# A change to a kernel

A Trainium2 kernel in raw Bass. Each change is traced through the code before it is run; then its result is given, and at the end why.

## The inputs

The reference program's inputs, by name, type and shape:

~~~text
L0_attn_x: float32 [8, 512, 128]
L0_attn_Wq: float32 [128, 128]
L0_attn_bq: float32 [128]
L0_attn_Wk: float32 [128, 128]
L0_attn_bk: float32 [128]
L0_attn_Wv: float32 [128, 128]
L0_attn_bv: float32 [128]
L0_attn_Wp: float32 [128, 128]
L0_attn_bp: float32 [128]
L0_attn_lambda_q1: float32 [8, 1, 8]
L0_attn_lambda_k1: float32 [8, 1, 8]
L0_attn_lambda_q2: float32 [8, 1, 8]
L0_attn_lambda_k2: float32 [8, 1, 8]
L0_ffn_router_weight: float32 [8, 128]
L0_ffn_ff_pre_act_weight: float32 [8, 512, 128]
L0_ffn_gate_weight: float32 [8, 512, 128]
L0_ffn_ff_post_act_weight: float32 [8, 128, 512]
L1_attn_W_K: float32 [16, 64, 128]
L1_attn_W_Q: float32 [16, 64, 128]
L1_attn_W_V: float32 [16, 64, 128]
L1_attn_W_O: float32 [128, 1024]
L1_ffn_router_w: float32 [128, 8]
L1_ffn_router_bias: float32 []
L1_ffn_gate_w: float32 [8, 128, 64]
L1_ffn_up_w: float32 [8, 128, 64]
L1_ffn_down_w: float32 [8, 64, 128]
L1_ffn_s_gate_w: float32 [128, 256]
L1_ffn_s_up_w: float32 [128, 256]
L1_ffn_s_down_w: float32 [256, 128]
~~~

## The kernel

This version passes the check below. Parts that the changes do not touch are left out, as marked.

~~~python
from collections import Counter
import numpy as np
import concourse.bass as bass
from concourse import mybir
from concourse.alu_op_type import AluOpType as ALU
F32 = mybir.dt.float32
F32R = mybir.dt.float32r
BF16 = mybir.dt.bfloat16
I32 = mybir.dt.int32
U32 = mybir.dt.uint32
ACT = mybir.ActivationFunctionType
AX = mybir.AxisListType
NB = 8
NT = 32
E = 8
CAP = 1280
LIST = (3584, 512)
CH = (256, 128)
# ... lines 19 to 24 stand in the diff
NEG = -1e10
NG = 4 * NB
AR1_AT = 16512
# ... lines 28 to 40 left out
    def wait_ge(self, sem, value):
        if value > self.seen.get(sem.name, 0):
            self.e.wait_ge(sem, value)
            self.seen[sem.name] = value
# ... lines 45 to 52 left out
    def inc(self, *mark):
        assert self.marks[self.n] == mark, (self.sem.name, self.marks[self.n], mark)
        self.n += 1
        return self.sem, self.step
    def at(self, *mark):
        return self.sem, self.value[mark]
class Chain:
# ... lines 60 to 62 left out
    def inc(self):
        self.n += 1
        return self.sem, 1
    def last(self):
        return self.sem, self.n
class Load:
    def __init__(self, nc, name):
        self.sem = nc.alloc_semaphore(name)
        self.n = 0
    def inc(self):
        self.n += 1
        return self.sem, 16
    def at(self, n):
        return self.sem, 16 * n
def schedule():
    units = []
    def add(kind, *key):
        units.append((kind, key))
# ... lines 81 to 89 left out
    def route(b):
        add("ln", "r", b)
        yield
        add("apply", "r", b)
        yield
        add("rturn", b)
        yield
        add("logits", "r", b)
        yield
        add("likely", "r", b)
        add("top", "r", b)
        yield
        add("chosen", "r", b)
        add("ahead", b)
        yield
        yield
        add("place", b)
        yield
        add("rows_at", b)
        yield
# ... lines 110 to 133 stand in the diff
            add("parts", Gr + 2)
        if b + 1 < NB:
            for m, when in enumerate((0, 1, 2, 2, 3, 3, 4, 5)):
                if when == at:
                    add("stack", b + 1, m)
        if n < NB:
            if at in (0, 2):
                add("ln2", "p", n, at // 2)
            if at in (4, 5):
                add("scale", "p", n, at - 4)
            if at == 12:
                add("bias_x", n)
            if at in (14, 15):
                add("low", "qk"[at - 14], n)
# ... lines 148 to 175 stand in the diff
    for unit in (("ln", "p", 0), ("ones_of_v",), ("apply", "p", 0), ("ln", "p", 1), ("turn", 0), ("apply", "p", 1),
                 ("q", 0), ("low", "q", 0), ("k", 0), ("low", "k", 0), ("turn", 1)):
        add(*unit)
    for m in range(8):
# ... lines 180 to 186 left out
    for n, more in enumerate(([("k", 1)], [("low", "k", 1)], [("v", 1), ("zero", 1)], [])):
# ... lines 188 to 202 left out
    for Gr in range(NG):
        b, g = Gr // 4, Gr % 4
        for kb in range(4):
# ... lines 206 to 222 left out
            behind(b, 4 * g + kb)
            if Gr == 0 and kb == 1:
# ... lines 225 to 236 stand in the diff
    half = [0]
    def last_batch():
        add("fin", NG - 1)
        yield
        yield from project(NB - 1)
    def qk_weights():
        for a in range(4):
            add("wqk", a)
            yield
    def capacity():
        add("weigh")
        yield
        while half[0] == 0:
            yield
        for bit in BITS:
            add("try", bit)
            yield
            add("spread", bit)
            yield
            add("hit", bit)
        add("over")
        yield
        add("spread", "more")
        yield
        add("more")
        yield
        add("tied")
        yield
        add("keep")
        yield
        for n in range(2):
            add("back", n)
            yield
        add("share")
        yield
# ... lines 272 to 291 left out
    def begin():
# ... lines 293 to 295 left out
            add("heads", 0, 0, a)
            yield
# ... lines 298 to 304 stand in the diff
    for p in range(NP_):
        if p == NCH[0] + 2:
            for x in side:
                pass
            side = begin()
        add("hidden", p, 0)
        add("hidden", p, 1)
        half[0] = 0
        next(side, None)
# ... lines 314 to 317 left out
        half[0] = 1
# ... lines 319 to 338 left out
        for late, to in ((0, b + 1), (16, b)):
# ... lines 340 to 440 left out
def program(nc, T, out):
# ... lines 442 to 446 left out
    PE, DVE, ACTE, POOL, SP = (Engine(e) for e in (nc.tensor, nc.vector, nc.scalar, nc.gpsimd, nc.sync))
    V, S, G, M, Q = nc.vector, nc.scalar, nc.gpsimd, nc.tensor, nc.sync
    def sb(name, shape, dt=F32):
        return nc.alloc_sbuf_tensor(name, shape, dt)
# ... lines 451 to 467 left out
    onesf = sb("onesf", [128, 128])
# ... lines 469 to 481 left out
               for i in range(2)]
    bank = [nc.alloc_psum_tensor(f"bank{i}", [128, 512], F32) for i in range(4)]
# ... lines 484 to 492 stand in the diff
    ewm, eg, eq, epos, etmp = (re_[:, n] for n in range(5))
# ... lines 494 to 500 stand in the diff
    sidx = [sb(f"sidx{n}", [128, NT], U32) for n in range(2)]
    idx = [sb(f"idx{n}", [128, NT], U32) for n in range(2)]
    widx = [sb(f"widx{h}", [128, NCH[h]], U32) for h in range(2)]
    ridx = [sb(f"ridx{h}", [128, NCH[h] * CH[h] // 128], U32) for h in range(2)]
    segm = sb("segm", [128, 256])
    xsT = sb("xsT", [128, 512])
    zrow = sb("zrow", [128, 512])
    wv1, wo1 = sb("wv1", [128, 1024]), sb("wo1", [128, 8, 128])
    gw1, uw1, dw1 = sb("gw1", [128, 768]), sb("uw1", [128, 768]), sb("dw1", [128, 6, 128])
    rt1, rb1 = sb("rt1", [128, E]), sb("rb1", [128, 1])
    nm1, den1, rd1 = (sb(n, [128, 8]) for n in ("nm1", "den1", "rd1"))
    xT4 = sb("xT4", [128, 4096])
    rows_in = [dram(f"rows_in{h}", [E * LIST[h], 128]) for h in range(2)]
# ... lines 514 to 570 left out
    c_pe, c_dve, c_act, c_pool = (Chain(nc, n) for n in ("own_pe", "own_dve", "own_act", "own_pool"))
    BY_ACT = ("turn", "shift", "at", "rturn", "place", "turn1", "rturn1")
    BY_DVE = ("q", "k", "v", "lam", "fin", "op", "logits", "table", "hit", "more", "tied", "heads", "op1", "down")
# ... lines 574 to 585 left out
        elif kind in BY_ACT or kind in BY_DVE:
            misc_uses.append((kind, *key))
    s_full = Signal(nc, "misc_full", misc_uses)
    s_mact = Signal(nc, "misc_by_act", [m for m in misc_uses if m[0] in BY_ACT or m[0] == "turn4"
                                        or (m[0] == "v1" and m[3] == 1)])
    s_mdve = Signal(nc, "misc_by_dve", [m for m in misc_uses if m[0] in BY_DVE or (m[0] == "v1" and m[3] == 0)])
    misc_before = dict(zip(misc_uses[1:], misc_uses))
    def misc_free(*use):
        if use not in misc_before:
            return s_full.sem, 0
        was = misc_before[use]
        return (s_mact if was in s_mact.value else s_mdve).at(*was)
    s_id = Signal(nc, "consts", [(n,) for n in ("zero_id", "ones", "half", "identf", "zrow", "mask0",
# ... lines 599 to 627 left out
    s_sum = Signal(nc, "sums", of("ahead"))
# ... lines 629 to 632 left out
    s_tab = Signal(nc, "table", of("table"))
# ... lines 634 to 667 left out
    s_t4a = Signal(nc, "gate_turned_taken", of("turn4"))
    a_x = [Load(nc, f"a_x{b}") for b in range(NB)]
    a_w0, a_rt, a_cst, a_w1, a_wqk, a_zr = (Load(nc, f"a_{n}") for n in ("w0", "rt", "cst", "w1", "wqk", "zr"))
    a_zq, a_st0 = Load(nc, "a_zq"), Load(nc, "a_st_first")
    a_dq, a_dk, a_dm, a_st, a_ones, a_ms, a_eo = (
        [Load(nc, f"a_{n}{i}") for i in range(2)] for n in ("dq", "dk", "dm", "st", "ones", "ms", "eo"))
    a_zero = [Load(nc, f"a_zero{b}") for b in range(NB)]
    a_sc = [Load(nc, f"a_sc{i}") for i in range(3)]
    a_wx, a_xe, a_ga = ([Load(nc, f"a_{n}{i}") for i in range(NWS)] for n in ("wx", "xe", "ga"))
    a_out = [Load(nc, f"a_out{b}") for b in range(NB)]
    def sc_ring(b):
# ... lines 679 to 684 stand in the diff
        b = Gr // 4
        return a_st0.at(8) if Gr == 0 else a_st[b % 2].at(8 * (b // 2 + 1))
# ... lines 687 to 693 left out
    xn_users = [(XN[k[1]], k[2]) for k in of("apply", "scale") if k[1] in XN and (k[0] == "apply" or k[3] == 0)]
# ... lines 695 to 710 left out
    def sync_program():
        def load(sem, dst, src):
            Q.dma_start(dst, src).then_inc(*sem.inc())
        def begin():
# ... lines 715 to 720 left out
        def late(n):
            if n == 0:
                SP.wait_ge(*stacked(0))
                SP.wait_ge(*stacked(1))
# ... lines 725 to 733 left out
        def qk_weights(a):
            if a == 0:
                SP.wait_ge(*low_done("k", NB - 1))
            elif a == 1:
                SP.wait_ge(*s_full.at("fin", NG - 1))
            else:
                SP.wait_ge(*s_full.at("at", NB - 4 + a))
            load(a_wqk, wqk[a], T["wqk1"][a])
        def q_rows(b):
            i = b % 2
            if b >= 2:
                SP.wait_ge(*stacked(4 * b - 5))
            SP.wait_ge(*s_hi.at("q", b))
            Q.dma_start(dq[i][:, 0:8, :], qkp[0][:, 0, :]).then_inc(*a_dq[i].inc())
            SP.wait_ge(*low_done("q", b))
            Q.dma_start(dq[i][:, 8:16, :], qkp[0][:, 1, :]).then_inc(*a_dq[i].inc())
        def k_rows(b):
# ... lines 751 to 753 left out
            if b >= 2:
                SP.wait_ge(*stacked(4 * b - 5))
            SP.wait_ge(*s_hi.at("k", b))
            for a in (0, 2):
                Q.dma_start(dk[i][:, 8 * a:8 * a + 8, :], qkp[1][:, 0, :]).then_inc(*a_dk[i].inc())
            SP.wait_ge(*low_done("k", b))
            Q.dma_start(dk[i][:, 8:16, :], qkp[1][:, 1, :]).then_inc(*a_dk[i].inc())
        def shift(Gr):
            i = Gr % 2
            SP.wait_ge(*s_mact.at("shift", Gr))
            if Gr >= 2:
                SP.wait_ge(*a_ms[i].at(2 * (Gr // 2)))
            Q.dma_start(dm[i], mT[i]).then_inc(*a_dm[i].inc())
        def clear(b, half):
            SP.wait_ge(*s_id.at("zrow"))
            h, at = (1, 0) if b == NB - 1 else (0, 512 * b)
            rows = rows_in[h].rearrange("(e n) d -> e n d", e=E)[4 * half:4 * half + 4, at:at + 512, :]
            Q.dma_start(rows.rearrange("e (p r) d -> p e (r d)", p=128),
                        zrow[:, None, :].broadcast_to([128, 4, 512])).then_inc(*a_zero[b].inc())
        def outward(p):
            i, (h, n) = p % 2, PASSES[p]
            w = CH[h]
            SP.wait_ge(*s_eo.at(p))
            Q.dma_start(rows_out[h][w * n:w * n + w, :].rearrange("(t p) d -> p t d", p=128),
                        eo[i][:, 0:w].rearrange("p (t d) -> p t d", d=128)).then_inc(*a_eo[i].inc())
        def down(t):
            if t % 4 == 3:
                b = t // 4
                SP.wait_ge(*s_mdve.at("down", t))
                Q.dma_start(oview[:, B4(b), :], x[:, B4(b), :]).then_inc(*a_out[b].inc())
        begin()
        mine = {"late": late, "q": q_rows, "k": k_rows, "shift": shift, "clear": clear,
                "outward": outward, "wqk": qk_weights, "down": down}
        for kind, key in order:
            if kind in mine:
                mine[kind](*key)
        for b in range(NB):
            SP.wait_ge(*a_out[b].at(1))
    def tensor_program():
        def turned(src, use):
            PE.wait_ge(*misc_free(*use))
            PE.wait_ge(*s_id.at("identf"))
            for t, s in enumerate(src[:, 128 * t:128 * t + 128] for t in range(4)):
                ins = M.transpose(misc[:, 128 * t:128 * t + 128].bitcast(F32R), s, identr[:, :])
            ins.then_inc(*s_full.inc(*use))
# ... lines 799 to 801 left out
        def q_rows(b):
            PE.wait_ge(*s_mact.at("turn", b))
            PE.wait_ge(*a_w0.at(4))
            PE.wait_ge(*misc_free("q", b))
            M.matmul(misc[:, :], w0[:, 0, :], xnT[b % 2][:, :], start=True, stop=True).then_inc(*s_full.inc("q", b))
        def k_rows(b):
            if b == 0:
                M.matmul(bank[0][:, :], w0[:, 1, :], xnT[0][:, :], start=True, stop=True).then_inc(*s_k0.inc(0))
                return
            PE.wait_ge(*misc_free("k", b))
            M.matmul(misc[:, :], w0[:, 1, :], xnT[b % 2][:, :], start=True, stop=True).then_inc(*s_full.inc("k", b))
        def v_rows(b):
            i = b % 2
            PE.wait_ge(*misc_free("v", b))
# ... lines 816 to 819 left out
        def lam_():
            PE.wait_ge(*s_nlv.at("dve"))
            PE.wait_ge(*s_id.at("ones"))
            PE.wait_ge(*misc_free("lam"))
            M.matmul(misc[:, 0:1], onesf[0:8, :], lamw[:, 23:24], start=True, stop=True).then_inc(*s_full.inc("lam"))
        def scores(Gr, c):
            b, i, qb, a = Gr // 4, 2 * (Gr % 4) + c // 8, c % 8 // 2, c % 2
            n, rows = s_sc.no[Gr, c], slice(64 * a, 64 * a + 64)
# ... lines 828 to 833 left out
        def shift(Gr):
            i = Gr % 2
            PE.wait_ge(*s_mp.at(Gr))
            PE.wait_ge(*misc_free("shift", Gr))
            PE.wait_ge(*s_id.at("identf"))
            M.transpose(misc[0:32, 0:128].bitcast(F32R), mp[i][:, :, :].rearrange("p q c -> p (q c)").bitcast(F32R),
                        identr[:, :]).then_inc(*s_full.inc("shift", Gr))
        def exp_(Gr, kb, j):
            b, i, a = Gr // 4, 2 * (Gr % 4) + j // 2, j % 2
            n, rows = s_st.no[Gr, kb, j], slice(64 * a, 64 * a + 64)
# ... lines 844 to 851 left out
        def pv(Gr, kb, j):
            b, g = Gr // 4, Gr % 4
            PE.wait_ge(*s_mdve.at("v", b))
# ... lines 855 to 862 left out
        def at(b):
            PE.wait_ge(*s_diff.at(b))
            turned(att_r[b % 2], ("at", b))
        def op(b):
            PE.wait_ge(*s_mact.at("at", b))
            PE.wait_ge(*misc_free("op", b))
# ... lines 869 to 872 left out
        def rturn(b):
            PE.wait_ge(*normed("r", b))
            turned(xs_r[b % 2], ("rturn", b))
        def logits(stage, b):
            if stage == "r":
                PE.wait_ge(*s_mact.at("rturn", b))
# ... lines 879 to 884 left out
            PE.wait_ge(*misc_free("logits", stage, b))
            for t in range(4):
                ins = M.matmul(misc[:, 8 * t:8 * t + 8], xT[:, 128 * t:128 * t + 128], w[:, :], start=True, stop=True)
            ins.then_inc(*s_full.inc("logits", stage, b))
        def place(b):
            h = int(b == NB - 1)
            ahead = rsum[:, 4 * b + h:4 * b + h + 4, :]
            PE.wait_ge(*s_sum.at(b))
            PE.wait_ge(*s_sel.at("r", b))
            PE.wait_ge(*s_id.at("ustrict"))
            PE.wait_ge(*misc_free("place", b))
# ... lines 896 to 906 stand in the diff
            if p:
                PE.wait_ge(*s_xeT.at(p - 1))
            else:
                PE.wait_ge(*s_oT.at(NG - 1))
            for t in range(w // 128):
                ins = M.transpose(row_bank[:, 128 * t:128 * t + 128].bitcast(F32R), xe_r[p % NWS][:, t, :],
                                  identr[:, :])
            ins.then_inc(*s_xet.inc(p))
        def hidden(p, f):
            W, w = wx[p % NWS], CH[PASSES[p][0]]
# ... lines 917 to 927 left out
        def outward(p):
# ... lines 929 to 936 left out
            for t in range(w // 128):
                for f in range(4):
                    ins = M.matmul(po[i][:, 128 * t:128 * t + 128], hT[i][f][:, 128 * t:128 * t + 128], W[:, f, :],
                                   start=(f == 0), stop=(f == 3))
# ... lines 941 to 947 stand in the diff
                PE.wait_ge(*s_try.at(what))
            PE.wait_ge(*misc_free(*use))
            M.matmul(misc[:, 0:src.shape[-1]], onesf[:, :], src, start=True, stop=True).then_inc(*s_full.inc(*use))
        def tied():
            af = eq.rearrange("p e t -> p (e t)")
            PE.wait_ge(*s_tied.at("eq"))
            PE.wait_ge(*misc_free("tied"))
            M.matmul(misc[:, 0:256], ustrict[:, :], af, start=True, stop=True)
            M.matmul(misc[:, 256:512], onesf[:, :], af, start=True, stop=True).then_inc(*s_full.inc("tied"))
# ... lines 957 to 959 left out
        def v1_(b, t, n):
# ... lines 961 to 963 left out
            if b == 0 and n:
# ... lines 965 to 968 left out
                M.matmul(bank[2][:, :], lhs, rhs, start=True, stop=True).then_inc(*s_b2.inc(b, t, n))
            else:
                PE.wait_ge(*misc_free("v1", b, t, n))
                M.matmul(misc[:, :], lhs, rhs, start=True, stop=True).then_inc(*s_full.inc("v1", b, t, n))
        def heads(b, r, a):
# ... lines 974 to 984 left out
            PE.wait_ge(*misc_free("heads", b, r, a))
            M.matmul(misc[:, :], wqk[2 * a + r // 4][:, 128 * k:128 * k + 128], xnT[b % 2][:, :], start=True,
                     stop=True).then_inc(*s_full.inc("heads", b, r, a))
        def scores1(u):
            b, r, qb = UNITS[u]
            s, w, i = u % 2, 128 * (qb + 1), (8 * b + r) % 2
            if u % 4 == 0:
                PE.wait_ge(*s_mdve.at("heads", b, r, 0))
# ... lines 993 to 997 left out
            for a in range(2):
                head = slice(64 * a, 64 * a + 64)
                M.matmul(pS[s][:, 512 * a:512 * a + w], yT[i][0][head, 128 * qb:128 * qb + 128],
                         yT[i][1][head, 0:w], start=True, stop=True).then_inc(*s_s1.inc(u, a))
# ... lines 1002 to 1088 left out
        mine = {"turn": turn, "q": q_rows, "k": k_rows, "v": v_rows, "lam": lam_, "scores": scores, "shift": shift,
# ... lines 1090 to 1099 left out
    def scalar_program():
# ... lines 1101 to 1105 left out
        def q_rows(b):
# ... lines 1107 to 1111 left out
        def k_rows(b):
# ... lines 1113 to 1126 left out
        def scale(stage, b, half):
# ... lines 1128 to 1136 left out
            for t in (2 * half, 2 * half + 1):
                ins = S.activation(dst[:, t, :], x[:, 4 * b + t, :], ACT.Identity, bias=nm[:, t:t + 1],
                                   scale=rstd[:, t:t + 1])
# ... lines 1140 to 1153 left out
        def shift(Gr):
# ... lines 1155 to 1168 left out
        def at(b):
            ACTE.wait_ge(*s_full.at("at", b))
            if b:
                ACTE.wait_ge(*s_full.at("op", b - 1))
            S.copy(aT[:, :], misc[:, :]).then_inc(*s_mact.inc("at", b))
        def rturn(b):
# ... lines 1175 to 1178 left out
        def logits(stage, b):
            ACTE.wait_ge(*s_mdve.at("logits", stage, b))
            S.activation(rd[:, B4(b), :], rd[:, B4(b), :], ACT.Exp).then_inc(*s_lexp.inc(stage, b))
        def place(b):
# ... lines 1183 to 1271 left out
        mine = {"turn": turn, "q": q_rows, "k": k_rows, "scale": scale, "lam": lam_, "zero": zero, "consts": consts, "shift": shift,
# ... lines 1273 to 1279 left out
    def vector_program():
        def after():
            DVE.wait_ge(*c_dve.last())
# ... lines 1283 to 1305 left out
        def ln2(stage, b, half):
# ... lines 1307 to 1393 left out
        def diff(b):
            i = b % 2
            DVE.wait_ge(*s_mdve.at("fin", 4 * b + 3))
            DVE.wait_ge(*s_mdve.at("lam"))
            V.scalar_tensor_tensor(att[i][:, :, 0:64], att[i][:, :, 64:128], nlv[:, 0:1], att[i][:, :, 0:64],
                                   ALU.mult, ALU.add).then_inc(*s_diff.inc(b))
        def op(b):
            DVE.wait_ge(*s_full.at("op", b))
            DVE.wait_ge(*s_xb.at(b))
            V.tensor_tensor(x[:, B4(b), :], misc[:, :].rearrange("p (t d) -> p t d", t=4), x[:, B4(b), :],
                            ALU.add).then_inc(*s_mdve.inc("op", b))
        def logits(stage, b):
            lg = misc[:, 0:32].rearrange("p (t e) -> p t e", e=E)
            DVE.wait_ge(*s_full.at("logits", stage, b))
            V.tensor_reduce(r32[0][:, B4(b)], lg, AX.X, ALU.max).then_inc(*c_dve.inc())
            after()
            V.tensor_tensor(rd[:, B4(b), :], lg, over(r32[0], b),
                            ALU.subtract).then_inc(*s_mdve.inc("logits", stage, b))
# ... lines 1412 to 1427 left out
        def chosen(stage, b):
# ... lines 1429 to 1431 left out
            last = rsrt[:, B, K - 1:K].broadcast_to([128, 4, E])
            V.tensor_tensor(rg[:, B, :], pr[:, B, :], last, ALU.is_gt)
            V.tensor_tensor(rq[:, B, :], pr[:, B, :], last, ALU.is_equal).then_inc(*c_dve.inc())
# ... lines 1435 to 1438 left out
        def place(b):
            B = B4(b)
# ... lines 1441 to 1445 left out
                                   ALU.mult).then_inc(*s_f.inc(b))
        def rows_at(b):
# ... lines 1448 to 1478 stand in the diff
            after()
            V.tensor_reduce(t_e, grid[0], AX.X, ALU.add)
# ... lines 1481 to 1492 stand in the diff
                return a.rearrange("p (c j) -> p c j", j=per)
            loc = tiles(escan[:, 0:nch * per])
            V.tensor_scalar(t_n, t_n, -1.0, None, ALU.add)
            V.scalar_tensor_tensor(loc, each(t_b), -float(CH[h]), tiles(c_row[:, 0:nch * per]), ALU.mult,
                                   ALU.add).then_inc(*c_dve.inc())
# ... lines 1498 to 1505 stand in the diff
            V.tensor_tensor(hT[p % 2][f][:, 0:w], pg[f][:, 0:w], sg[f][:, 0:w], ALU.mult).then_inc(*s_hm.inc(p, f))
        def outward(p):
            i, w = p % 2, CH[PASSES[p][0]]
            DVE.wait_ge(*s_out.at(p))
# ... lines 1510 to 1516 stand in the diff
            DVE.wait_ge(*s_sel.at("r", NB - 1))
            V.tensor_tensor(rd, rp, rsel, ALU.mult).then_inc(*c_dve.inc())
# ... lines 1519 to 1525 left out
            V.tensor_tensor(rw, rd, r32[2][:, :, None].broadcast_to([128, NT, E]), ALU.mult).then_inc(*c_dve.inc())
            after()
            V.scalar_tensor_tensor(ewm, by_expert(rw), -1.0, by_expert(rsel), ALU.add, ALU.add)
            V.memset(tau, 0.0).then_inc(*c_dve.inc())
        def try_(bit):
# ... lines 1531 to 1536 left out
            V.tensor_tensor(re_[:, 1:4], ewm[:, None, :, :].broadcast_to(four),
                            cand[:, :, :, None].broadcast_to(four), ALU.is_ge).then_inc(*c_dve.inc())
            after()
            V.tensor_reduce(cnt3, re_[:, 1:4], AX.X, ALU.add).then_inc(*s_try.inc(bit))
        def hit_(bit):
            DVE.wait_ge(*s_full.at("hit", bit))
            V.scalar_tensor_tensor(flat3[2], misc[:, 0:24], CAP - 0.5, flat3[0], ALU.is_ge,
                                   ALU.mult).then_inc(*s_mdve.inc("hit", bit))
            DVE.wait_ge(*s_mdve.at("hit", bit))
            V.tensor_reduce(hit, hit3.rearrange("p k e -> p e k"), AX.X, ALU.max).then_inc(*c_dve.inc())
            after()
            V.tensor_tensor(tau, tau, hit, ALU.max).then_inc(*c_dve.inc())
        def over_():
            after()
            V.tensor_tensor(eg, ewm, every(tau), ALU.is_gt).then_inc(*c_dve.inc())
            V.tensor_tensor(eq, ewm, every(tau), ALU.is_equal).then_inc(*s_tied.inc("eq"))
            after()
            V.tensor_reduce(cnt, eg, AX.X, ALU.add).then_inc(*s_try.inc("more"))
        def more():
            DVE.wait_ge(*s_full.at("more"))
            V.tensor_copy(hit, misc[:, 0:8]).then_inc(*s_mdve.inc("more"))
        def tied():
# ... lines 1559 to 1561 left out
            V.tensor_tensor(escan, escan, misc[:, 256:512], ALU.subtract).then_inc(*c_dve.inc())
            after()
            V.tensor_tensor(epos.rearrange("p e t -> p (e t)"), misc[:, 0:256], escan,
                            ALU.add).then_inc(*s_mdve.inc("tied"))
        def keep():
            DVE.wait_ge(*s_mdve.at("tied"))
            V.tensor_tensor(epos, epos, every(hit), ALU.add).then_inc(*c_dve.inc())
            after()
# ... lines 1570 to 1583 stand in the diff
            f = (rf0, rf1)[n]
            after()
            V.tensor_tensor(rd, f, rpos, ALU.mult)
# ... lines 1587 to 1591 left out
            V.tensor_scalar(idx[n][:, 0:28], r32[0][:, 0:28], float(ROWS[0]), None, ALU.add)
            ins = V.tensor_scalar(idx[n][:, 28:32], r32[0][:, 28:32], float(ROWS[1]), None, ALU.add)
# ... lines 1594 to 1614 left out
        def v1_(b, t, n):
# ... lines 1616 to 1624 left out
            V.tensor_copy(v1[b % 2][:, t, 0:512], misc[:, :]).then_inc(*s_mdve.inc("v1", b, t, 0))
        def heads(b, r, a):
# ... lines 1627 to 1632 left out
            V.tensor_copy(yT[n % 2][a], misc[:, :]).then_inc(*s_mdve.inc("heads", b, r, a))
        def soft(u):
            w = 128 * (UNITS[u][2] + 1)
            DVE.wait_ge(*s_id.at("mask"))
# ... lines 1637 to 1660 left out
        def weigh1(b):
            B = B4(b)
# ... lines 1663 to 1684 left out
        mine = {"ln": ln, "ln2": ln2, "apply": apply, "ones_of_v": ones_of_v, "low": low,
# ... lines 1686 to 1695 left out
    def pool_program():
        def after():
            POOL.wait_ge(*c_pool.last())
        def begin():
# ... lines 1700 to 1746 left out
        def ln2(stage, b, half):
# ... lines 1748 to 1754 left out
        def stack(b, m):
            i, part, m = b % 2, m // 8, m % 8
# ... lines 1757 to 1766 left out
            if m < 4:
                POOL.wait_ge(*a_dq[i].at(2 * (b // 2 + 1)))
                POOL.wait_ge(*a_zq.at(2))
                dst, src, rows, of_ = qst[i], dq[i], 18 if n else 16, 0
            else:
                POOL.wait_ge(*a_dk[i].at(3 * (b // 2 + 1)))
                dst, src, rows, of_ = kst[i], dk[i], 16, 8 * n
# ... lines 1774 to 1776 left out
        def parts(Gr):
# ... lines 1778 to 1780 left out
            if Gr >= 2:
                POOL.wait_ge(*s_full.at("shift", Gr - 2))
            G.tensor_copy(mp[i][:, :, 0:4].bitcast(F32R), mv_).then_inc(*c_pool.inc())
            after()
            G.tensor_tensor(mp[i][:, :, 4:8].bitcast(F32R), mv_, mp[i][:, :, 0:4],
                            ALU.subtract).then_inc(*s_mp.inc(Gr))
# ... lines 1787 to 1795 left out
        def chosen(stage, b):
            B, K = B4(b), (2 if stage == "r" else 4)
# ... lines 1798 to 1805 left out
        def ahead(b):
# ... lines 1807 to 1810 left out
            for t in range(4):
# ... lines 1812 to 1814 left out
                ins.then_inc(*(c_pool.inc() if t < 3 else s_sum.inc(b)))
        def place(b):
            B, h = B4(b), int(b == NB - 1)
            if b:
                POOL.wait_ge(*s_sum.at(b))
            POOL.wait_ge(*s_mact.at("place", b))
# ... lines 1821 to 1826 left out
        def rows_at(b):
# ... lines 1828 to 1830 left out
            ins.then_inc(*s_sidx.inc(b))
        def scatter(b, t):
            h = int(b == NB - 1)
            POOL.wait_ge(*s_sidx.at(b))
            POOL.wait_ge(*normed("r", b))
            POOL.wait_ge(*a_zero[b].at(2))
            for n in range(2):
                G.indirect_dma_start(
                    rows_in[h], bass.IndirectOffsetOnAxis(ap=sidx[n][:, 4 * b + t:4 * b + t + 1], axis=0),
# ... lines 1840 to 1851 stand in the diff
                POOL.wait_ge(*st_done(NB - 2))
            per = CH[h] // 128
            for j in range(per):
                G.indirect_dma_start(
                    xe[i][:, j, :], None, rows_in[h],
                    bass.IndirectOffsetOnAxis(ap=ridx[h][:, per * n + j:per * n + j + 1],
# ... lines 1858 to 1864 stand in the diff
                POOL.wait_ge(*pv_done(NB - 1 if i > 1 else NB - 2))
                POOL.wait_ge(*st_done(NB - 2))
            G.indirect_dma_start(
                wx_at[i], None, wx_rows,
                bass.IndirectOffsetOnAxis(ap=widx[h][:, n:n + 1], axis=0)).then_inc(*a_wx[i].inc())
        def fetch(b, t, n):
# ... lines 1871 to 1880 left out
            else:
                POOL.wait_ge(*a_eo[0].at((NCH[0] + 1) // 2))
                POOL.wait_ge(*a_eo[1].at(NCH[0] // 2))
            G.indirect_dma_start(
                gat[t][n], None, rows_out[h],
                bass.IndirectOffsetOnAxis(ap=idx[n][:, 4 * b + t:4 * b + t + 1],
                                          axis=0)).then_inc(*a_ga[t].inc())
# ... lines 1888 to 1900 left out
        mine = {"ln": ln, "ln2": ln2, "bias_x": bias_x, "zero": zero, "consts": consts, "ones": ones, "stack": stack, "parts": parts,
# ... lines 1902 to 1912 left out
def layout(inputs):
# ... lines 1914 to 1929 left out
    for n, m in (("gw1", "gate_w"), ("uw1", "up_w")):
        r[n] = c(np.concatenate([f["L1_ffn_" + m].transpose(1, 0, 2).reshape(128, 512), f["L1_ffn_s_" + m]], axis=1))
    r["dw1"] = c(np.concatenate([f["L1_ffn_down_w"].reshape(512, 128), f["L1_ffn_s_down_w"]])
                 .reshape(6, 128, 128).transpose(1, 0, 2))
    r["ones"] = np.ones((2, 4096), np.float32)
    r["zeros"] = np.zeros((16, 1024), np.float32)
    r["rt1"] = c(f["L1_ffn_router_w"])
    r["rb1"] = c(np.broadcast_to(f["L1_ffn_router_bias"], (128, 1)))
    p = np.arange(128, dtype=np.float32)[:, None]
    def row(v):
        return np.broadcast_to(np.asarray(v, np.float32)[None], (128, len(v)))
# ... lines 1941 to 1947 stand in the diff
    from concourse.bass_utils import run_bass_kernel_spmd
    arrays = layout(inputs)
# ... lines 1950 to 1956 left out
~~~

## The check

Each version is built for the chip and then run in the instruction-level simulator with its race detector on. The run must end, and the outputs must be finite and agree with the reference within bounds. A version can fail by a data race, a semaphore race, a deadlock, NaN or inf, wrong values, a read of memory that it has not written, or a refusal by the build. The simulator fills memory that was never written with NaN and refuses most reads of bytes that still belong to an earlier tile.

## Change 1, to the kernel above

~~~diff
--- before.py
+++ after.py
@@ -19,6 +19,8 @@
 NCH = (35, 15)
 ROWS = (NCH[0] * CH[0], NCH[1] * CH[1])
 PASSES = [(h, n) for h in range(2) for n in range(NCH[h])]
+EARLY = 6 * 4 - (E - 1)
+PARTS = ((0, 0, EARLY), (0, EARLY, NCH[0] - EARLY), (1, 0, NCH[1]))
 NP_ = len(PASSES)
 EPS = 1.1920929e-07
 LN_EPS = 1e-5
@@ -110,24 +112,43 @@
         for t in range(4):
             add("scatter", b, t)
             yield
-    def table(h):
-        add("table", h)
-        yield
+            yield
+    def list_rows(b):
+        add("place", b)
+        yield
+        yield
+        add("rows_at", b)
+        yield
+        yield
+        for t in range(4):
+            add("scatter", b, t)
+            yield
+            yield
+    def table(part):
+        add("table", part)
+        yield
+    def in_turn(*parts):
+        parts = list(parts)
+        while parts:
+            for p in list(parts):
+                if next(p, p) is p:
+                    parts.remove(p)
+                else:
+                    yield
     def beside(b, at):
-        Gr, p, last = 4 * b + at // 4, b - 1, b == NB - 1
+        Gr, p = 4 * b + at // 4, b - 1
         if at % 4 == 0:
             return [("shift", Gr + 1)] if Gr + 1 < NG else []
         if at % 4 == 1:
             return [("fin", Gr - 1)] if Gr else []
         units = {2: ("at", p), 3: ("op", p), 6: ("v", b + 1), 7: ("turn", b + 2), 10: ("rturn", p),
                  11: ("logits", "r", p), 14: ("q", b + 2), 15: ("k", b + 2)}
-        if last:
-            units = {2: ("at", p), 3: ("op", p), 7: ("rturn", p), 10: ("logits", "r", p), 14: ("place", p),
-                     15: ("table", 0)}
+        if b == NB - 1 and at == 6:
+            return [("table", 0)]
         u = units.get(at)
         return [u] if u and 0 <= u[-1] < NB and u != ("v", 1) else []
     def behind(b, at):
-        Gr, p, n, last = 4 * b + at // 4, b - 1, b + 2, b == NB - 1
+        Gr, p, n = 4 * b + at // 4, b - 1, b + 2
         if at % 4 == 1 and Gr + 1 < NG:
             add("land", Gr + 1)
         if at % 4 == 3 and Gr + 2 < NG:
@@ -148,28 +169,26 @@
         if b > 0:
             if at == 1:
                 add("diff", p)
-            if at == 4:
-                add("ln2", "r", p, 0)
-            if at == (4 if last else 6):
-                add("ln2", "r", p, 1)
-            if at in ((6,) if last else (8, 9)):
-                for half in (0, 1) if last else (at - 8,):
-                    add("scale", "r", p, half)
-            if at == (11 if last else 12):
+            if at in (4, 6):
+                add("ln2", "r", p, at // 2 - 2)
+            if at in (8, 9):
+                add("scale", "r", p, at - 8)
+            if at == 12:
                 add("likely", "r", p)
                 add("top", "r", p)
-            if at == (12 if last else 13):
+            if at == 13:
                 add("chosen", "r", p)
                 add("ahead", p)
-            if last and at == 15:
-                add("rows_at", p)
         if b > 1:
             if at == 0:
                 add("place", p - 1)
             if at == 2:
                 add("rows_at", p - 1)
-            if at in (4, 6, 8, 10) if not last else at in (3, 4, 5, 6):
-                add("scatter", p - 1, at - 3 if last else at // 2 - 2)
+            if at in (4, 6, 8, 10):
+                add("scatter", p - 1, at // 2 - 2)
+        if b == NB - 1 and at in (12, 14):
+            add("weights", at // 2 - 6)
+            add("rows", at // 2 - 6)
         if at in (9, 13):
             add("clear", b, at // 4 - 2)
     add("zero", 0)
@@ -225,12 +244,6 @@
                 add("late", 0)
             if Gr == 2 and kb == 1:
                 add("late", 1)
-    for t in (0, 1):
-        add("scatter", NB - 2, 2 * t)
-        add("scatter", NB - 2, 2 * t + 1)
-    for t in (0, 1):
-        add("weights", t)
-        add("rows", t)
     for j in order_of(NG - 1):
         add("pv", NG - 1, 3, j)
     add("take", NG - 1)
@@ -298,7 +311,8 @@
     def chained(*parts):
         for p in parts:
             yield from p
-    side = chained(last_batch(), route(NB - 1), table(1), qk_weights(), capacity())
+    side = in_turn(chained(last_batch(), route(NB - 1), table(2), qk_weights(), capacity()),
+                   chained(list_rows(NB - 2), table(1)))
     add("rows", 2)
     add("weights", 2)
     add("xturn", 0)
@@ -484,9 +498,10 @@
     pS = [nc.alloc_psum_tensor(f"pS{i}", [128, 1024], F32) for i in range(2)]
     misc = bank[3]
     rt0 = sb("rt0", [128, E])
-    cst = sb("cst", [128, 193])
+    cst = sb("cst", [128, 202])
     c_pass, c_row, c_p, c_seg8 = cst[:, 0:35], cst[:, 35:105], cst[:, 105:106], cst[:, 106:138]
-    c_steps, c_list = (cst[:, 138:154], cst[:, 154:170]), (cst[:, 170:178], cst[:, 178:186])
+    c_list = cst[:, 170:178], cst[:, 178:186]
+    c_steps = cst[:, 186:202], cst[:, 138:154], cst[:, 154:170]
     rr = sb("rr", [128, 11, NT, E])
     rd, rp, rsrt, rg, rq, rpx, rsel, rw, rpos, rf0, rf1 = (rr[:, n] for n in range(11))
     re_ = sb("re", [128, 5, E, NT])
@@ -494,7 +509,7 @@
     rsum = sb("rsum", [128, NT + 2, E])
     escan_ = sb("escan", [128, 256])
     escan = escan_[:, :]
-    rs8 = sb("rs8", [128, 96])
+    rs8 = sb("rs8", [128, 184])
     tab = sb("tab", [128, 4, NCH[0]])
     r32 = [sb(f"r32_{n}", [128, NT]) for n in range(4)]
     kw_ = [sb(f"kw{n}", [128, NT]) for n in range(2)]
@@ -679,6 +694,8 @@
         return 2 if b == NB - 1 else b % 2
     def scattered(b):
         return a_sc[sc_ring(b)].at(8 if b == NB - 1 else 8 * (b // 2 + 1))
+    def part_of(p):
+        return 0 if p < EARLY else 1 + PASSES[p][0]
     def rows_in_of(p):
         return a_xe[p % NWS].at(sum(CH[PASSES[q][0]] // 128 for q in range(p % NWS, p + 1, NWS)))
     def stacked(Gr):
@@ -896,11 +913,11 @@
             M.matmul(misc[:, 0:32], ustrict[:, :], flat(rsel, b), start=True, stop=False)
             M.matmul(misc[:, 0:32], onesf[:, :], ahead.rearrange("p t e -> p (t e)"), start=False,
                      stop=True).then_inc(*s_full.inc("place", b))
-        def table(h):
-            PE.wait_ge(*s_sum.at(NB - 2 + h))
-            PE.wait_ge(*misc_free("table", h))
-            M.matmul(misc[:, 0:8], onesf[:, :], rsum[:, 33 if h else 28, :], start=True,
-                     stop=True).then_inc(*s_full.inc("table", h))
+        def table(part):
+            PE.wait_ge(*s_sum.at(NB - 3 + part))
+            PE.wait_ge(*misc_free("table", part))
+            M.matmul(misc[:, 0:8], onesf[:, :], rsum[:, (24, 28, 33)[part], :], start=True,
+                     stop=True).then_inc(*s_full.inc("table", part))
         def xturn(p):
             w = CH[PASSES[p][0]]
             PE.wait_ge(*rows_in_of(p))
@@ -941,7 +958,7 @@
             ins.then_inc(*s_out.inc(p))
         def spread(what):
             if what == "more":
-                src, use = rs8[:, 68:76], ("more",)
+                src, use = rs8[:, 128:136], ("more",)
                 PE.wait_ge(*s_try.at("more"))
             else:
                 src, use = rq[:, 3:6, :].rearrange("p k e -> p (k e)"), ("hit", what)
@@ -1448,31 +1465,59 @@
             for n, src in enumerate((rg, rq)):
                 DVE.wait_ge(*s_pick.at(b, n))
                 V.tensor_reduce(r32[n][:, B4(b)], src[:, B4(b), :], AX.X, ALU.add).then_inc(*s_red.inc(b, n))
-        def table(h):
-            nch, per = NCH[h], CH[h] // 128
-            nall, cend, cbase, tot = (rs8[:, 32 * h + a:32 * h + b] for a, b in ((0, 8), (8, 16), (16, 24), (24, 25)))
-            DVE.wait_ge(*s_full.at("table", h))
+        limit, begin, further = (rs8[:, 152 + 8 * n:160 + 8 * n] for n in range(3))
+        def of_part(part, *span):
+            return rs8[:, 40 * part + span[0]:40 * part + span[1]]
+        def table(part):
+            h, first, nch = PARTS[part]
+            per = CH[h] // 128
+            nall, cend, cbase, tot, early = (of_part(part, *n) for n in ((0, 8), (8, 16), (16, 24), (24, 25), (32, 40)))
+            DVE.wait_ge(*s_full.at("table", part))
             DVE.wait_ge(*s_seg.at("seg"))
             DVE.wait_ge(*a_cst.at(1))
-            V.tensor_copy(nall, misc[:, 0:8]).then_inc(*s_mdve.inc("table", h))
-            DVE.wait_ge(*s_mdve.at("table", h))
+            V.tensor_copy(nall, misc[:, 0:8]).then_inc(*s_mdve.inc("table", part))
+            DVE.wait_ge(*s_mdve.at("table", part))
             steps = etmp.rearrange("p e t -> p (e t)")[:, 0:128].rearrange("p (e s) -> p e s", s=16)
             V.tensor_tensor(steps, nall[:, :, None].broadcast_to([128, E, 16]),
-                            c_steps[h][:, None, :].broadcast_to([128, E, 16]), ALU.is_gt).then_inc(*c_dve.inc())
+                            c_steps[part][:, None, :].broadcast_to([128, E, 16]),
+                            ALU.is_gt if part else ALU.is_ge).then_inc(*c_dve.inc())
             after()
             V.tensor_reduce(cbase, steps, AX.X, ALU.add).then_inc(*c_dve.inc())
             after()
+            if part == 1:
+                V.tensor_tensor(cbase, cbase, of_part(0, 32, 40), ALU.subtract).then_inc(*c_dve.inc())
+                after()
             V.tensor_tensor_scan(cend, segm[:, 1:9], cbase, 0.0, ALU.mult, ALU.add).then_inc(*c_dve.inc())
             after()
-            V.tensor_tensor(cbase, cend, cbase, ALU.subtract)
-            V.tensor_scalar(tot, cend[:, 7:8], -1.0, None, ALU.add).then_inc(*c_dve.inc())
-            after()
+            V.tensor_tensor(cbase, cend, cbase, ALU.subtract).then_inc(*c_dve.inc())
+            after()
+            if part == 0:
+                V.tensor_scalar(cend, cend, float(EARLY), None, ALU.min)
+                V.tensor_scalar(cbase, cbase, float(EARLY), None, ALU.min).then_inc(*c_dve.inc())
+                after()
+                V.tensor_tensor(early, cend, cbase, ALU.subtract).then_inc(*c_dve.inc())
+                V.tensor_scalar(begin, cbase, float(CH[0]), -float(ROWS[0]), ALU.mult, ALU.add)
+                after()
+                V.tensor_scalar(limit, early, float(CH[0]), None, ALU.mult).then_inc(*c_dve.inc())
+            else:
+                V.tensor_scalar(tot, cend[:, 7:8], -1.0, None, ALU.add).then_inc(*c_dve.inc())
+            if part == 1:
+                V.tensor_tensor(early, cbase, of_part(0, 32, 40), ALU.subtract).then_inc(*c_dve.inc())
+                after()
+                V.tensor_tensor(further, early, of_part(0, 16, 24), ALU.subtract).then_inc(*c_dve.inc())
+                after()
+                V.tensor_scalar(further, further, float(EARLY), float(CH[0]), ALU.add, ALU.mult).then_inc(*c_dve.inc())
+            after()
+            first_of = early if part == 1 else cbase
             t_c, t_e, t_n, t_b = (tab[:, n, 0:nch] for n in range(4))
             grid = [re_[:, 2 * a:2 * a + 2].rearrange("p a e t -> p (a e t)")[:, 0:8 * nch]
                     .rearrange("p (c e) -> p c e", e=E) for a in range(2)]
             wide, pair = [128, nch, E], [128, nch, per]
-            V.tensor_scalar(t_c, c_pass[:, 0:nch], tot, None, ALU.min).then_inc(*c_dve.inc())
-            after()
+            if part:
+                V.tensor_scalar(t_c, c_pass[:, 0:nch], tot, None, ALU.min).then_inc(*c_dve.inc())
+                after()
+            else:
+                t_c = c_pass[:, 0:nch]
             V.tensor_tensor(grid[0], t_c[:, :, None].broadcast_to(wide), cend[:, None, :].broadcast_to(wide), ALU.is_ge)
             V.tensor_tensor(grid[1], t_c[:, :, None].broadcast_to(wide), cbase[:, None, :].broadcast_to(wide),
                             ALU.is_ge).then_inc(*c_dve.inc())
@@ -1481,12 +1526,12 @@
             V.tensor_tensor(grid[1], grid[1], grid[0], ALU.subtract).then_inc(*c_dve.inc())
             after()
             V.tensor_tensor(grid[0], grid[1], nall[:, None, :].broadcast_to(wide), ALU.mult)
-            V.tensor_tensor(grid[1], grid[1], cbase[:, None, :].broadcast_to(wide), ALU.mult).then_inc(*c_dve.inc())
+            V.tensor_tensor(grid[1], grid[1], first_of[:, None, :].broadcast_to(wide), ALU.mult).then_inc(*c_dve.inc())
             after()
             V.tensor_reduce(t_n, grid[0], AX.X, ALU.add)
             V.tensor_reduce(t_b, grid[1], AX.X, ALU.add).then_inc(*c_dve.inc())
             after()
-            V.tensor_scalar(widx[h][:, :], t_e, 128.0, c_p, ALU.mult, ALU.add)
+            V.tensor_scalar(widx[h][:, first:first + nch], t_e, 128.0, c_p, ALU.mult, ALU.add)
             def each(a):
                 return a[:, :, None].broadcast_to(pair)
             def tiles(a):
@@ -1498,8 +1543,8 @@
             after()
             V.tensor_tensor(loc, loc, each(t_n), ALU.min).then_inc(*c_dve.inc())
             after()
-            V.scalar_tensor_tensor(tiles(ridx[h][:, :]), each(t_e), float(LIST[h]), loc, ALU.mult,
-                                   ALU.add).then_inc(*s_tab.inc(h))
+            V.scalar_tensor_tensor(tiles(ridx[h][:, per * first:per * (first + nch)]), each(t_e), float(LIST[h]), loc,
+                                   ALU.mult, ALU.add).then_inc(*s_tab.inc(part))
         def hidden(p, f):
             w = CH[PASSES[p][0]]
             DVE.wait_ge(*s_silu.at(p, f))
@@ -1510,7 +1555,7 @@
             if p >= 2:
                 DVE.wait_ge(*a_eo[i].at(p // 2))
             V.tensor_copy(eo[i][:, 0:w], po[i][:, 0:w]).then_inc(*s_eo.inc(p))
-        tau, cnt, hit, skip = (rs8[:, 60 + 8 * n:68 + 8 * n] for n in range(4))
+        tau, cnt, hit, skip = (rs8[:, 120 + 8 * n:128 + 8 * n] for n in range(4))
         cand, cnt3, hit3 = (rq[:, 3 * n:3 * n + 3, :] for n in range(3))
         flat3, four = [a.rearrange("p k e -> p (k e)") for a in (cand, cnt3, hit3)], [128, 3, E, NT]
         def weigh():
@@ -1570,14 +1615,19 @@
             V.scalar_tensor_tensor(eq, epos, CAP - 0.5, eq, ALU.is_lt, ALU.mult).then_inc(*c_dve.inc())
             after()
             V.tensor_tensor(by_expert(rg), eg, eq, ALU.add).then_inc(*c_dve.inc())
-            for h in range(2):
-                V.tensor_scalar(skip, rs8[:, 32 * h + 16:32 * h + 24], float(CH[h]), -float(ROWS[h]), ALU.mult,
-                                ALU.add).then_inc(*c_dve.inc())
-                after()
-                part = rpos[:, 28 * h:28 + 4 * h, :]
-                V.tensor_tensor(part, part, skip[:, None, :].broadcast_to([128, 4 if h else 28, E]),
-                                ALU.add).then_inc(*c_dve.inc())
-                after()
+            head, tail = [128, 28, E], [128, 4, E]
+            past = re_[:, 4].rearrange("p e t -> p (e t)")[:, 0:28 * E].rearrange("p (t e) -> p t e", e=E)
+            V.tensor_tensor(past, rpos[:, 0:28, :], limit[:, None, :].broadcast_to(head), ALU.is_ge)
+            V.tensor_scalar(skip, of_part(2, 16, 24), float(CH[1]), -float(ROWS[1]), ALU.mult,
+                            ALU.add).then_inc(*c_dve.inc())
+            after()
+            V.tensor_tensor(past, past, further[:, None, :].broadcast_to(head), ALU.mult)
+            V.tensor_tensor(rpos[:, 0:28, :], rpos[:, 0:28, :], begin[:, None, :].broadcast_to(head), ALU.add)
+            V.tensor_tensor(rpos[:, 28:32, :], rpos[:, 28:32, :], skip[:, None, :].broadcast_to(tail),
+                            ALU.add).then_inc(*c_dve.inc())
+            after()
+            V.tensor_tensor(rpos[:, 0:28, :], rpos[:, 0:28, :], past, ALU.add).then_inc(*c_dve.inc())
+            after()
             V.tensor_tensor(rw, rw, rg, ALU.mult)
             V.tensor_tensor(rpos, rpos, rg, ALU.mult).then_inc(*c_dve.inc())
         def back(n):
@@ -1840,12 +1890,14 @@
                     xs[b % 2][:, t, :], None).then_inc(*a_sc[sc_ring(b)].inc())
         def rows(p):
             i, (h, n) = p % NWS, PASSES[p]
-            POOL.wait_ge(*s_tab.at(h))
-            if h:
+            POOL.wait_ge(*s_tab.at(part_of(p)))
+            if part_of(p) == 2:
                 POOL.wait_ge(*scattered(NB - 1))
-            else:
+            elif part_of(p) == 1:
+                POOL.wait_ge(*scattered(NB - 2))
+            else:
+                POOL.wait_ge(*scattered(NB - 4))
                 POOL.wait_ge(*scattered(NB - 3))
-                POOL.wait_ge(*scattered(NB - 2))
             if p >= NWS:
                 POOL.wait_ge(*s_xet.at(p - NWS))
             else:
@@ -1858,7 +1910,7 @@
                                               axis=0)).then_inc(*a_xe[i].inc())
         def weights(p):
             i, (h, n) = p % NWS, PASSES[p]
-            POOL.wait_ge(*s_tab.at(h))
+            POOL.wait_ge(*s_tab.at(part_of(p)))
             if p >= NWS:
                 POOL.wait_ge(*s_out.at(p - NWS))
             else:
@@ -1941,7 +1993,7 @@
     r["cst"] = c(np.concatenate(
         [row(np.arange(35)), 128 * row(np.arange(70)) + p, p, row(np.tile([0] + [1] * 7, 4))]
         + [row(CH[h] * np.arange(16)) for h in range(2)] + [row(LIST[h] * np.arange(E)) for h in range(2)]
-        + [row(np.zeros(7))], axis=1))
+        + [row(CH[0] * (1 + np.arange(16)))], axis=1))
     return r
 def kernel(**inputs):
     from concourse import bacc
~~~

### Trace

1. Hunks in order.
- Constants: `EARLY = 6*4-7 = 17`; `PARTS` is (0,0,17), (0,17,18), (1,0,15).
- **Schedule**: `route` gains a yield per scatter; `list_rows` and `in_turn` are new, and `table(h)` becomes `table(part)`. Batch 7 loses its special timing, and table 0 moves to slot 6. Weights and rows 0 and 1 move to slots 12 and 14. Batch 6's place, rows_at and scatters, plus table 1, become a second side chain.
- Memory: `cst` 193 to 202 columns, `rs8` 96 to 184; `c_steps` has three entries; `part_of` is new.
- PE: `table` reads `rsum` rows 24, 28, 33; `spread` reads `rs8[:, 128:136]`.
- DVE: `table` works per part; `tau..skip` move; `keep` uses `limit`, `begin`, `further` and `past`.
- Pool: `rows` and `weights` wait per part. Host: last `cst` block.

2. Columns of `cst`: 35+70+1+32 = 138, then 16+16 = 154 and 170, 8+8 = 186, 16 = 202. Slice 186:202 is 256·(1..16); 138:154 is 256·(0..15); 154:170 is 128·(0..15). These match `c_steps[0..2]`. Every column is filled by the host and read after `a_cst.at(1)`.

3. Columns of `rs8`: parts at 0–39, 40–79, 80–119; `tau` 120, `cnt` 128, `hit` 136, `skip` 144 to 151; `limit` 152, `begin` 160, `further` 168 to 175. All fit in 184 without overlap, and `spread("more")` reads 128:136, which is `cnt`. The growth is 388 bytes per partition; no total can be formed. Lines that might name `rs8` elsewhere are left out, as are lines of the vector program where a helper called `begin` could be shadowed.

4. Can part 0 have fewer than 17 chunks, since it no longer clamps to `tot`? Two choices per token over 6·512 tokens give 6144 entries. `is_ge` against 256, 512, … counts full chunks. At most 8·255 = 2040 entries lie in remainders, so at least 4104/256 = 16.03, hence 17 full chunks exist. Each c in 0..16 has an owner. After `min` with 17, an expert beyond the cut has cbase = cend = 17, and `is_ge` is false for c ≤ 16, so `t_e` is right.

5. Part 1: cbase = ceil(n/256) − early0, at most 35 − 17 = 18 in total. Its exclusive prefix is cbase1, and `early` of part 1 is cbase1 − early0. So loc = 256c + offset − 256(cbase1 − early0): the first remaining chunk starts at 256·early0. Passes past `tot` clamp to the last expert, and loc is limited by `t_n`. Slices are `ridx[0]` 0:34 and 34:70, `widx[0]` 0:17 and 17:35, disjoint from what Pool reads under `s_tab.at(0)`.

6. Does `keep` invert that map? A position below 256·early0 gets +256·cbase0 − ROWS. One at or above also gets `further` = 256·(cbase1 − early0 − cbase0 + 17), so its row is 256·(17 + cbase1 − early0) + pos, exactly the pass order. The clamped part 0 `cbase` at columns 16:24 survives until table 1 reads it.

7. DVE ordering. In part 0 the `cend` minimum carries no increment, but the following `cbase` minimum does, and `after()` precedes `early`. Vector is strict FIFO, and the `grid` pair has the same form. `begin` precedes the incremented `limit`. In part 1 `tot`, `early` and `further` each carry increments with waits between. In `keep`, `past` is written, waited for through `skip`, multiplied, waited for and added; all operands are SBUF and 28·8 = 224 of 256 columns are used. `past` shares `etmp` with table's `steps`, which is used earlier on the same queue.

8. Could table 1 destroy `ewm`, whose bytes its grid uses? It is added by chain 2's step 13: two steps for place, two for rows_at, eight for scatters, then table. `in_turn` alternates, so that is the 26th `next(side)`. Chain 1 is then still in `last_batch` or `route(7)`; `weigh` follows table 2 and `qk_weights`, many steps later. That ordering holds.

9. Does table 1 come before `rows(17)` on Pool? If not, Pool could wait at `rows(17)` for scatters of batch 6 that stand behind it. The printed loop shows one `next` with half 0, and `half[0] = 1` follows. With two per pass the 26th falls in p = 12. `rows(2)` precedes the loop, so a prefetch three ahead reaches 17 at p = 14. The loop lines that fix this are left out; the margin looks small but positive.

10. Semaphores. `rows(0)` at slot 12 waits `scattered(4)` = 384 on ring 0 and `scattered(5)` = 384 on ring 1. Batch 6 also increments ring 0, so can its increments satisfy the first? Its scatters come later in Pool order than `rows(0)`, and `seen` suppresses repeats. ring 0's reuse for xs is guarded too: batch 6's scatter waits `normed("r", 6)`. From pass 17, `scattered(6)` = 512 is awaited.

11. DRAM overlap: gathers of part 0's later passes may now run beside batch 6's scatters into `rows_in[0]`. Part 0 reads positions below 256·floor(n/256) of the lists after batch 5, and batch 6 writes at n and above. The rows are disjoint. Would whole-tensor tracking object? `clear(6)` waits only for `zrow`, while `scatter(4)` waits only up to its own `a_zero[b]`; those accesses already run unordered over different rows, so exact rows must count.

12. PE reads `rsum[:, 24]` after `s_sum.at(5)`, while `ahead` of batch 6 uses the slots from there onward and comes at slot 13, after table 0 at slot 6. `misc` turns follow the unit order, so `misc_free` covers the moved table and place.

13. Early rows and weights write slots 0 and 1 in batch 7. The waits `st_done(NB - 2)` and `pv_done(NB - 2)` remain and are for batch 6, whose work is earlier in PE order. With batch 6's scatter no longer awaited by passes 0 to 16, a slot sharing bytes with `xs[0]` would race; the printed lines show no such sharing.

14. The forecast is a pass. The riskiest access is the part 0 gather beside batch 6's scatter, closed by `is_ge` full chunks together with `scattered(NB - 4)` and `scattered(NB - 3)`. The leading residual risk is a deadlock at `rows(17)` if the unseen pass loop prefetches further; next is an unseen alias or name.

Verdict before the run: it passes the check (chance of passing: 77 in 100).

### Result

The version passed the check. It also gave the right result on a Trainium2 chip.

## Why change 1 passed

A near version failed with a data race:

~~~text
RaceCondition: Single-core race (core 0)
READ(rs8) without proper synchronization with prior op WRITE(rs8) which is DVE instruction #858, but this READ is only synchronized with DVE instructions through #857.
Prior Instruction I-15824 : DVE TensorTensor wait:S[own_dve]>=158 out=[dt.float32@rs8_set+32:[[184, 128], [1, 8]]] in=[dt.float32@rs8_set+8:[[184, 128], [1, 8]], dt.float32@rs8_set+16:[[184, 128], [1, 8]]] op=AluOpType.subtract  update:S[own_dve]++1
[cut]
~~~

From that version to this one (the hunks that bear on the fault; 5 others are left out):

~~~diff
--- before.py
+++ after.py
@@ -1488,6 +1497,7 @@
                 after()
                 V.tensor_tensor(early, cend, cbase, ALU.subtract).then_inc(*c_dve.inc())
-                V.tensor_scalar(limit, early, float(CH[0]), None, ALU.mult)
                 V.tensor_scalar(begin, cbase, float(CH[0]), -float(ROWS[0]), ALU.mult, ALU.add)
+                after()
+                V.tensor_scalar(limit, early, float(CH[0]), None, ALU.mult).then_inc(*c_dve.inc())
             else:
                 V.tensor_scalar(tot, cend[:, 7:8], -1.0, None, ALU.add).then_inc(*c_dve.inc())
~~~

The easiest place to break is part 0's new arithmetic in `rs8`. `early` is written by `V.tensor_tensor(early, cend, cbase, ALU.subtract).then_inc(*c_dve.inc())`, and `limit` reads those same eight columns. The line that keeps it right is the `after()` between `begin` and `limit`: it waits for `c_dve.last()`, which at that point is `early`'s increment. `begin` may run ahead of it, since it reads only `cbase`, waited for before `early`.

The near version had `limit` directly after `early` with no wait. Its message names the write `rs8_set+32`, eight wide, as `+8` minus `+16`: part 0's `early` from `cend` and `cbase`, instruction #858. A later read was ordered only through #857. The message is cut before the reader, which is likely that `limit`, the next instruction to read `early`.

The rule comes from the message and a skill page: on the Vector engine, issue order does not make a read after a write safe without a semaphore wait. The Trainium skill reports stale reads on trn2 in such pairs. Whether the near version would go wrong on a chip was not run.

Giving `limit` an increment, where neither `limit` nor `begin` had one, also lets the later `after()` cover both `begin` and `limit`.

The trace in hindsight. Step 7 came nearest: it checked the DVE waits of the part 0 block, but its words "`begin` precedes the incremented `limit`" leave out the `after()` between them, on which `limit`'s read of `early` depends. Step 7 is false where it says "`tot`, `early` and `further` each carry increments with waits between": no wait stands between `tot` and `early` in part 1. None is needed, as `early` reads `cbase` and part 0's columns, not `tot`.

Recounted and right: 388 bytes, 17 chunks, 26th `next`, 384 and 512.

Steps 9, 12 and 13 rested partly on left-out lines. The pass settles, for the simulator, step 9's doubt about `rows(17)`, step 11's about whole-tensor tracking and step 13's about shared bytes.

To carry over. When new Vector arithmetic chains small results through one scratch tile, check for each read that a semaphore wait or an explicit drain covers the instruction that wrote those columns, by its own increment or that of a later Vector compute instruction; issue order on the engine does not supply it.
